# Attention layer and state-space layer, each followed by top-two expert routing

A Trainium2 kernel in raw Bass, and a series of changes to it. Each change is traced through the code, then its result is given.

The kernel runs in phases separated by `nc.all_engine_barrier()`: setup, attention with routing, experts, state space with routing, experts, and a last gather and store. Attention and state space walk over `NPAIR` = 8 pairs of 64-step chunks for both batches, and `Route` normalizes each row, picks two of eight experts, and scatters the row with indirect DMAs into each chosen expert's region of `dram.inputs`. `vector_plan` then lists `NTILE` = 40 tiles of 128 rows, with a start row and an owner each, and turns every token's input row into a row of the compact result buffer, kept in `m.slots`. `experts` loads tile t from its planned row, applies the owner's two-layer network, and stores the result at row `t * P`; `Gather` fetches each token's two results by `m.slots`, weights them by `m.gates`, and adds `m.x`. Within a phase the engines are ordered by named semaphores, mostly one increment per step and pair, and these are cleared when the phase's ExitStack closes.

## The inputs

The reference program's inputs, by name, type and shape:

~~~text
L0_attn_a_x: float32 [2, 1024, 128]
L0_attn_a_Wq: float32 [128, 128]
L0_attn_a_Wk: float32 [128, 128]
L0_attn_a_Wv: float32 [128, 128]
L0_attn_a_Wf: float32 [128, 256]
L0_attn_a_g_norm_w: float32 [32]
L0_attn_a_Wo: float32 [128, 128]
L0_attn_b_log_Lam_real: float32 [64]
L0_attn_b_Lam_imag: float32 [64]
L0_attn_b_B_real: float32 [64, 128]
L0_attn_b_B_imag: float32 [64, 128]
L0_attn_b_C_real: float32 [128, 64]
L0_attn_b_C_imag: float32 [128, 64]
L0_attn_b_D: float32 [128]
L0_attn_b_log_dt: float32 [1]
L0_attn_b_W_out: float32 [128, 128]
L0_attn_b_b_out: float32 [128]
L0_ffn_router_w: float32 [128, 8]
L0_ffn_router_b: float32 [8]
L0_ffn_W1: float32 [8, 128, 512]
L0_ffn_b1: float32 [8, 512]
L0_ffn_W2: float32 [8, 512, 128]
L0_ffn_b2: float32 [8, 128]
~~~

## The kernel

This version passes the check below. Parts that the changes do not touch are left out, as marked.

~~~python
from contextlib import ExitStack
from types import SimpleNamespace
import numpy as np
import concourse.bass as bass
from concourse import mybir
F32 = mybir.dt.float32
F32R = mybir.dt.float32r
U32 = mybir.dt.uint32
I32 = mybir.dt.int32
ALU = mybir.AluOpType
ACT = mybir.ActivationFunctionType
AX_X = mybir.AxisListType.X
P = 128
B = 2
T = 1024
D = 128
H = 4
K = D // H
M = 64
C = 64
NCHUNK = T // C
NPAIR = NCHUNK // 2
GATE_NORM = 8.0
EPS = 1e-5
E = 8
FF = 512
FB = FF // P
N = 64
NTILE = B * T * 2 // P + E
REGION = B * T + P
SPARE = E * REGION - (NTILE - E) * P
ROWS = E * REGION + E * P
LN_MAX = float(2 ** 60)
# ... lines 34 to 36 left out
ROUND = 12582912.0
LEVELS = 10
BIN_AT, ANGLES_AT, MAPS_AT = 4, 17, 44
def constants():
# ... lines 41 to 44 left out
    cols = {
# ... lines 46 to 51 left out
        "experts": np.tile(np.arange(E), (P, 1)),
        "base": np.tile(np.arange(E) * REGION, (P, 1)),
        "tiles": np.tile(np.arange(NTILE), (P, 1)),
        "tile_rows": np.tile(np.arange(NTILE) * P, (P, 1)),
        "powers": np.tile(2.0 ** np.arange(LEVELS), (P, 1)),
# ... lines 57 to 62 left out
    return np.concatenate(list(cols.values()), 1).astype(np.float32), where
def wait(eng, sem, count):
    if isinstance(count, int) and count <= 0:
        return
    eng.wait_ge(sem, count)
def wait_apart(eng, sem, count, reached):
    eng.wait_ge(reached, 1)
    wait(eng, sem, count)
class Pair:
    def __init__(self, n, half, par):
# ... lines 73 to 75 left out
def over_pairs(eng, body):
    body(Pair(0, 0, 0))
    with eng.Fori(0, (NPAIR - 2) // 2) as i:
        body(Pair(i * 2 + 1, i, 1))
        body(Pair(i * 2 + 2, i + 1, 0))
    body(Pair(NPAIR - 1, (NPAIR - 1) // 2, (NPAIR - 1) % 2))
FIRST, LAST = Pair(0, 0, 0), Pair(NPAIR - 1, (NPAIR - 1) // 2, (NPAIR - 1) % 2)
def is_first(pair):
    return isinstance(pair.n, int) and pair.n == 0
def is_last(pair):
    return isinstance(pair.n, int) and pair.n == NPAIR - 1
def named_semaphores(ctx, nc, prefix, names):
    sems = {n: nc.alloc_semaphore(name=prefix + n) for n in names.split()}
    ctx.callback(nc.clear_and_free_semaphores, list(sems.values()))
    return SimpleNamespace(**sems)
def memory(ctx, nc):
    def sb(name, *free, dt=F32):
        return ctx.enter_context(nc.sbuf_tensor(name, [P, *free], dt))
# ... lines 94 to 98 left out
    m.psum = ctx.enter_context(nc.psum_tensor("banks", [P, 8, 512], F32))
# ... lines 100 to 119 left out
    m.w_out = sb("w_out", D)
    m.w_out_t = sb("w_out_t", D)
    m.out_cos = sb("out_cos", D)
    m.out_sin = sb("out_sin", D)
    m.out_x = sb("out_x", D)
    m.d_col = sb("d_col", 1)
    m.b_out = sb("b_out_rows", D)
    m.lam = sb("lam", 4)
    m.mag = sb("mag", P)
    m.cos = sb("cos_table", T)
    m.sin = sb("sin_table", T)
    m.gates = sb("gates", NPAIR * 4)
    m.chosen = sb("chosen", NPAIR * 4)
    m.slot_of = sb("slot_of", NPAIR * 4)
    m.slots = sb("slots", NPAIR * 4, dt=U32)
    m.next_slot = sb("next_slot", E)
    m.plan = sb("plan", 2 * NTILE + E, dt=I32)
    m.zero = sb("zero_rows", D)
    return m
def setup(nc, m, a, dram):
    with ExitStack() as ctx:
        def sb(name, *free, dt=F32):
            return ctx.enter_context(nc.sbuf_tensor(name, [P, *free], dt))
        s = named_semaphores(ctx, nc, "su_", """const_in attn_in x_in expert_in route_in space_in zero zeroed
            g_norm_w dve act pe""")
        th = sb("su_theta", 2)
# ... lines 146 to 156 left out
        def _(sp):
            sp.dma_start(m.const[:], a["constants"]).then_inc(s.const_in, 16)
            for b in range(B):
                sp.dma_start(m.x[C * b:C * b + C, :].rearrange("p (c d) -> p c d", d=D),
                             a["L0_attn_a_x"][b].rearrange("(c t) d -> t c d", t=C)).then_inc(s.x_in, 16)
            for w, (lo, hi) in (("Wf", (0, 256)), ("Wk", (256, 384)), ("Wv", (384, 512))):
                sp.dma_start(m.w_zkv[:, lo:hi], a["L0_attn_a_" + w]).then_inc(s.attn_in, 16)
            sp.dma_start(m.w_q[:], a["L0_attn_a_Wq"]).then_inc(s.attn_in, 16)
            sp.dma_start(m.w_o[:], a["L0_attn_a_Wo"]).then_inc(s.attn_in, 16)
            g = a["L0_attn_a_g_norm_w"].rearrange("(v o) -> v o", o=1)
            for h in range(H):
                sp.dma_start(m.g_norm[K * h:K * h + K, :], g).then_inc(s.attn_in, 16)
            sp.dma_start(m.w_router[:], a["L0_ffn_router_w"]).then_inc(s.route_in, 16)
            sp.dma_start(m.b_router[0:1, :], a["L0_ffn_router_b"].rearrange("(o e) -> o e", o=1)).then_inc(s.route_in, 16)
            sp.dma_start(m.b2[0:E, :], a["L0_ffn_b2"]).then_inc(s.route_in, 16)
            for i, side in enumerate(("real", "imag")):
                half_ = slice(N * i, N * i + N)
                for col, name in ((0, "log_Lam_real"), (1, "Lam_imag")):
                    sp.dma_start(m.lam[half_, col:col + 1],
                                 a["L0_attn_b_" + name].rearrange("(n o) -> n o", o=1)).then_inc(s.space_in, 16)
                sp.dma_start(m.b_in[half_, :], a["L0_attn_b_B_" + side]).then_inc(s.space_in, 16)
                sp.dma_start(m.c_mats[:, half_], a["L0_attn_b_C_" + side]).then_inc(s.space_in, 16)
            sp.dma_start(m.lam[:, 2:3], a["L0_attn_b_log_dt"].partition_broadcast(P)).then_inc(s.space_in, 16)
            sp.dma_start(m.w_out[:], a["L0_attn_b_W_out"]).then_inc(s.space_in, 16)
            sp.dma_start(m.d_col[:], a["L0_attn_b_D"].rearrange("(h o) -> h o", o=1)).then_inc(s.space_in, 16)
            sp.dma_start(m.b_out[:], a["L0_attn_b_b_out"].partition_broadcast(P)).then_inc(s.space_in, 16)
            sp.dma_start(m.w1[:].rearrange("p (e f) -> p e f", e=E),
                         a["L0_ffn_W1"].rearrange("e d f -> d e f")).then_inc(s.expert_in, 16)
            for e in range(E):
                sp.dma_start(m.w2[:, e * FF:(e + 1) * FF].rearrange("f (k d) -> f k d", k=FB),
                             a["L0_ffn_W2"][e].rearrange("(k f) d -> f k d", f=P)).then_inc(s.expert_in, 16)
            sp.dma_start(m.b1[:], a["L0_ffn_b1"].rearrange("e f -> (e f)").partition_broadcast(P)).then_inc(s.expert_in, 16)
            sp.wait_ge(s.zero, 1)
            for rows in dram.inputs:
                for i in range(E):
                    sp.dma_start(rows[E * REGION + i * P:E * REGION + (i + 1) * P, :], m.zero[:]).then_inc(s.zeroed, 16)
            sp.wait_ge(s.zeroed, 16 * E * len(dram.inputs))
            sp.wait_ge(s.x_in, 16 * B)
            sp.wait_ge(s.route_in, 48)
        @block.vector
        def _(dve):
            count = [0]
            def own(ins):
                count[0] += 1
                ins.then_inc(s.dve, 1)
                dve.wait_ge(s.dve, count[0])
            nc.vector.memset(m.zero[:], 0.0).then_inc(s.zero, 1)
            nc.vector.memset(m.mag[:], 1.0)
            nc.vector.memset(m.cos[:, 0:1], 1.0)
# ... lines 206 to 259 left out
        def _(act):
            act.wait_ge(s.space_in, 16 * 12)
            nc.scalar.activation(m.lam[:, 3:4], m.lam[:, 2:3], ACT.Exp).then_inc(s.act, 1)
            nc.scalar.activation(eL[:, 0:1], m.lam[:, 0:1], ACT.Exp).then_inc(s.act, 1)
            act.wait_ge(s.act, 2)
            nc.scalar.mul(eL[:, 0:1], eL[:, 0:1], m.lam[:, 3:4]).then_inc(s.act, 1)
            act.wait_ge(s.act, 3)
            nc.scalar.activation(eL[:, 1:2], eL[:, 0:1], ACT.Exp, scale=-1.0).then_inc(s.act, 1)
            act.wait_ge(s.dve, ANGLES_AT)
            nc.scalar.activation(ws[:], ang[:], ACT.Sin).then_inc(s.act, 1)
            nc.scalar.activation(half[:], ang[:], ACT.Sin, scale=0.5).then_inc(s.act, 1)
        @block.tensor
        def _(pe):
            pe.wait_ge(s.dve, BIN_AT)
            pe.transpose(m.bank[0][:, 0:128], m.b_in[:], m.c["ident"])
            pe.transpose(m.bank[0][:, 128:256], m.w_out[:], m.c["ident"]).then_inc(s.pe, 1)
            pe.wait_ge(s.dve, MAPS_AT)
            pe.matmul(m.bank[1][:, 0:128], m.c_mats[:, 0:128], m.w_out_t[:], start=True, stop=True)
            pe.matmul(m.bank[1][:, 128:256], m.c_mats[:, 128:256], m.w_out_t[:], start=True, stop=True).then_inc(s.pe, 1)
# ... lines 279 to 285 left out
class Route:
    def __init__(self, ctx, nc, m, a, dram, prefix):
        def sb(name, *free, dt=F32):
            return ctx.enter_context(nc.sbuf_tensor(prefix + name, [P, *free], dt))
        self.nc, self.m = nc, m
        self.rows_out = dram.inputs[0] if prefix == "ra_" else dram.inputs[1]
        self.s = named_semaphores(ctx, nc, prefix, """
            stats mv var_eps rstd xn x_t_ps x_t logits_ps logits top index index_f picks marked margin exp_margin
            gate_sum gate1 gates weighed combined c_t_ps c_t bias_ps rank_ps place moved picked slot_f slots
# ... lines 295 to 301 left out
        self.index = sb("index", 2, 8, dt=U32)
        self.index_f = sb("index_f", 2, 2)
        self.picks = sb("picks", 2, 2, E)
        self.marked = sb("marked", 2, E)
# ... lines 306 to 308 left out
        self.gates = sb("gates", 2, 2)
        self.weighed = sb("weighed", 2, 2, E)
        self.combined = sb("combined", 2, E)
        self.c_t = sb("combined_t", 2, P)
        self.place = sb("place", 2, E)
        self.picked = sb("picked", 2, 2, E)
        self.slot_f = sb("slot_f", 4)
        self.slots = [sb(f"slots{i}", 4, dt=U32) for i in range(2)]
        self.count = sb("count", E)
        self.tiles = sb("expert_tiles", E)
        self.tiles_to = sb("tiles_up_to", E)
        self.cmp = sb("compare", NTILE, E)
        self.cmp_row = sb("compare_row", NPAIR * 4, E)
        self.lead = sb("lead", NPAIR * 4)
        self.owner = sb("owner", NTILE)
        self.row = sb("row", NTILE)
        self.spare = sb("spare", NTILE)
    def scattered(self, par):
        return (self.s.scattered0, self.s.scattered1)[par]
    def vector_norm(self, dve, n):
        nc, s, ln = self.nc, self.s, self.ln
        wait_apart(dve, self.x_written, n.n + 1, self.ready)
        for u in range(2):
            ins = nc.vector.bn_stats(ln.stats[:, u, :], self.x_in[n.par][:, u, :])
        ins.then_inc(s.stats, 1)
        wait(dve, s.stats, n.n + 1)
        nc.vector.memset(ln.carrier[:], 0.0)
        for u in range(2):
            nc.vector.bn_aggr(ln.mv[:, u, :], ln.stats[:, u, :]).then_inc(s.mv, 1)
        wait(dve, s.mv, (n.n + 1) * 2)
        nc.vector.tensor_scalar(ln.ve[:], ln.mv[:, :, 1], EPS, None, ALU.add).then_inc(s.var_eps, 1)
    def gpsimd_norm(self, pool, n, minus_half):
        wait(pool, self.s.var_eps, n.n + 1)
        wait(pool, self.s.xn, n.n)
        self.nc.gpsimd.tensor_tensor(self.ln.rstd[:], self.ln.ve[:], minus_half[:, 0, 0:2], ALU.pow).then_inc(self.s.rstd, 1)
    def vector_normed(self, dve, n):
        wait(dve, self.s.rstd, n.n + 1)
# ... lines 346 to 388 left out
    def vector_choose(self, dve, n):
        nc, m, s = self.nc, self.m, self.s
        wait(dve, s.logits_ps, n.n + 1)
        nc.vector.tensor_copy(self.logits[:].rearrange("p u e -> p (u e)"),
                              self.bank[:, 0:2 * E]).then_inc(s.logits, 1)
        wait_apart(dve, s.logits, n.n + 1, self.ready)
        for u in range(2):
            nc.vector.max(self.top[:, u, :], self.logits[:, u, :]).then_inc(s.top, 1)
        wait(dve, s.top, (n.n + 1) * 2)
        nc.vector.tensor_tensor(self.margin[:], self.top[:, :, 1], self.top[:, :, 0], ALU.subtract).then_inc(s.margin, 1)
        for u in range(2):
            nc.vector.max_index(self.index[:, u, :], self.top[:, u, :], self.logits[:, u, :]).then_inc(s.index, 1)
        wait(dve, s.index, (n.n + 1) * 2)
        nc.vector.tensor_copy(self.index_f[:], self.index[:, :, 0:2]).then_inc(s.index_f, 1)
        wait(dve, s.index_f, n.n + 1)
        nc.vector.tensor_tensor(self.picks[:].rearrange("p u k e -> p (u k) e"),
                                m.c["experts"].unsqueeze(1).to_broadcast([P, 4, E]),
                                self.index_f[:].rearrange("p u k -> p (u k)").unsqueeze(2).to_broadcast([P, 4, E]),
                                ALU.is_equal).then_inc(s.picks, 1)
        nc.vector.tensor_copy(m.chosen[:, bass.ds(n.n * 4, 4)], self.index_f[:].rearrange("p u k -> p (u k)"))
        wait(dve, s.picks, n.n + 1)
        nc.vector.tensor_tensor(self.marked[:], self.picks[:, :, 0, :], self.picks[:, :, 1, :], ALU.add).then_inc(s.marked, 1)
        wait(dve, s.exp_margin, n.n + 1)
        nc.vector.tensor_scalar(self.gate_sum[:], self.e_margin[:], 1.0, None, ALU.add).then_inc(s.gate_sum, 1)
        wait(dve, s.gate_sum, n.n + 1)
        nc.vector.reciprocal(self.gates[:, :, 0], self.gate_sum[:]).then_inc(s.gate1, 1)
        wait(dve, s.gate1, n.n + 1)
        nc.vector.tensor_tensor(self.gates[:, :, 1], self.gates[:, :, 0], self.e_margin[:], ALU.mult).then_inc(s.gates, 1)
        wait(dve, s.gates, n.n + 1)
        nc.vector.tensor_tensor(self.weighed[:].rearrange("p u k e -> p (u k) e"),
                                self.picks[:].rearrange("p u k e -> p (u k) e"),
                                self.gates[:].rearrange("p u k -> p (u k)").unsqueeze(2).to_broadcast([P, 4, E]),
                                ALU.mult).then_inc(s.weighed, 1)
        nc.vector.tensor_copy(m.gates[:, bass.ds(n.n * 4, 4)], self.gates[:].rearrange("p u k -> p (u k)"))
        wait(dve, s.weighed, n.n + 1)
        nc.vector.tensor_tensor(self.combined[:], self.weighed[:, :, 0, :], self.weighed[:, :, 1, :], ALU.add).then_inc(s.combined, 1)
    def vector_place(self, dve, n):
        nc, m, s = self.nc, self.m, self.s
        wait(dve, s.rank_ps, n.n + 1)
        nc.vector.tensor_tensor(self.place[:], self.bank[:, 0:2 * E].rearrange("p (u e) -> p u e", u=2),
                                m.next_slot[:].unsqueeze(1).to_broadcast([P, 2, E]), ALU.add).then_inc(s.place, 1)
        wait(dve, s.place, n.n + 1)
        nc.vector.tensor_tensor(m.next_slot[:], m.next_slot[:], self.bank[:, 2 * E:3 * E], ALU.add).then_inc(s.moved, 1)
        wait(dve, s.place, n.n + 1)
        for u in range(2):
            ins = nc.vector.tensor_tensor(self.picked[:, u], self.picks[:, u],
                                          self.place[:, u, :].unsqueeze(1).to_broadcast([P, 2, E]), ALU.mult)
        ins.then_inc(s.picked, 1)
        wait(dve, s.picked, n.n + 1)
        nc.vector.tensor_reduce(self.slot_f[:], self.picked[:].rearrange("p u k e -> p (u k) e"), AX_X,
                                ALU.add).then_inc(s.slot_f, 1)
        wait(dve, s.slot_f, n.n + 1)
        wait(dve, self.scattered(n.par), n.half * 64)
        nc.vector.tensor_copy(self.slots[n.par][:], self.slot_f[:]).then_inc(s.slots, 1)
        nc.vector.tensor_copy(m.slot_of[:, bass.ds(n.n * 4, 4)], self.slot_f[:])
        wait(dve, s.bias_ps, n.n + 1)
        nc.vector.tensor_tensor(m.x[:, bass.ds(n.n * 2 * D, 2 * D)], self.x_in[n.par][:].rearrange("p u d -> p (u d)"),
                                self.bank[:, 0:256], ALU.add).then_inc(s.bias_added, 1)
    def gpsimd_scatter(self, pool, n):
        wait_apart(pool, self.s.slots, n.n + 1, self.ready)
        for u in range(2):
            for k in range(2):
                self.nc.gpsimd.indirect_dma_start(
                    self.rows_out[:, :], bass.IndirectOffsetOnAxis(ap=self.slots[n.par][:, 2 * u + k:2 * u + k + 1], axis=0),
                    self.xn[n.par][:, u, :], None).then_inc(self.scattered(n.par), 16)
    def gpsimd_wait(self, pool):
        for par in range(2):
            pool.wait_ge(self.scattered(par), 64 * (NPAIR // 2))
    def vector_plan(self, dve):
        nc, m, s = self.nc, self.m, self.s
        steps = [0]
        def own(ins):
            steps[0] += 1
            ins.then_inc(s.plan, 1)
            dve.wait_ge(s.plan, steps[0])
        dve.wait_ge(s.moved, NPAIR)
        own(nc.vector.tensor_tensor(self.count[:], m.next_slot[:], m.c["base"], ALU.subtract))
        own(nc.vector.tensor_scalar(self.tiles[:], self.count[:], 1.0 / P, 0.5 - 0.5 / P, ALU.mult, ALU.add))
        own(nc.vector.tensor_scalar(self.tiles[:], self.tiles[:], ROUND, None, ALU.add))
        own(nc.vector.tensor_scalar(self.tiles[:], self.tiles[:], -ROUND, None, ALU.add))
        own(nc.vector.tensor_tensor_scan(self.tiles_to[:], m.c["ones"][:, 0:E], self.tiles[:], 0.0, ALU.mult, ALU.add))
        by_tile = [P, NTILE, E]
        own(nc.vector.tensor_tensor(self.cmp[:], self.tiles_to[:].unsqueeze(1).to_broadcast(by_tile),
                                    m.c["tiles"].unsqueeze(2).to_broadcast(by_tile), ALU.is_le))
        own(nc.vector.tensor_reduce(self.owner[:], self.cmp[:], AX_X, ALU.add))
        own(nc.vector.tensor_tensor(self.tiles[:], self.tiles[:], self.tiles_to[:], ALU.subtract))
        own(nc.vector.scalar_tensor_tensor(self.tiles[:], self.tiles[:], float(P), m.c["base"], ALU.mult, ALU.add))
        own(nc.vector.tensor_tensor(self.cmp[:], self.owner[:].unsqueeze(2).to_broadcast(by_tile),
                                    m.c["experts"].unsqueeze(1).to_broadcast(by_tile), ALU.is_equal))
        own(nc.vector.tensor_tensor(self.cmp[:], self.cmp[:], self.tiles[:].unsqueeze(1).to_broadcast(by_tile), ALU.mult))
        own(nc.vector.tensor_reduce(self.row[:], self.cmp[:], AX_X, ALU.add))
        own(nc.vector.tensor_tensor(self.row[:], self.row[:], m.c["tile_rows"], ALU.add))
        own(nc.vector.tensor_scalar(self.spare[:], self.owner[:], float(E), float(SPARE), ALU.is_equal, ALU.mult))
        own(nc.vector.tensor_tensor(self.row[:], self.row[:], self.spare[:], ALU.add))
        by_row = [P, NPAIR * 4, E]
        own(nc.vector.tensor_tensor(self.cmp_row[:], m.chosen[:].unsqueeze(2).to_broadcast(by_row),
                                    m.c["experts"].unsqueeze(1).to_broadcast(by_row), ALU.is_equal))
        own(nc.vector.tensor_tensor(self.cmp_row[:], self.cmp_row[:], self.tiles[:].unsqueeze(1).to_broadcast(by_row), ALU.mult))
        own(nc.vector.tensor_reduce(self.lead[:], self.cmp_row[:], AX_X, ALU.add))
        nc.vector.tensor_tensor(m.slots[:], m.slot_of[:], self.lead[:], ALU.subtract)
        nc.vector.tensor_copy(m.plan[:, 0:NTILE], self.row[:])
        nc.vector.tensor_scalar(m.plan[:, NTILE:2 * NTILE], self.owner[:], float(E - 1), None, ALU.min)
        nc.vector.tensor_copy(m.plan[:, 2 * NTILE:], m.next_slot[:]).then_inc(s.planned, 1)
    def sync_tails(self, sp):
        sp.wait_ge(self.s.planned, 1)
        for e in range(E):
            row = sp.value_load(self.m.plan[0:1, 2 * NTILE + e:2 * NTILE + e + 1], min_val=e * REGION,
                                max_val=e * REGION + B * T)
            sp.dma_start(self.rows_out[bass.ds(row, P), :], self.m.zero[:]).then_inc(self.s.tails_out, 16)
        sp.wait_ge(self.s.tails_out, 16 * E)
def attention_and_route(nc, m, a, dram):
    with ExitStack() as ctx:
        def sb(name, *free, dt=F32):
            return ctx.enter_context(nc.sbuf_tensor("at_" + name, [P, *free], dt))
        def sb2(name, *free, dt=F32):
            return [sb(f"{name}{i}", *free, dt=dt) for i in range(2)]
        s = named_semaphores(ctx, nc, "at_", """
            stats mv var_eps rstd xn x_t_ps x_t z_ps qk_ps exp_z exp_kqk capped log1 soft ge_ready
# ... lines 507 to 559 left out
        def _(pe):
# ... lines 561 to 692 left out
            def body(n):
# ... lines 694 to 716 left out
                project_out(n)
                wait(pe, s.d_sb, n.n + 2 if not is_last(n) else NPAIR)
            x_transposed(FIRST)
            project(FIRST)
# ... lines 721 to 725 left out
        def _(dve):
# ... lines 727 to 768 left out
            def softplus(n):
                wait(dve, s.log1, n.n + 1)
                nc.vector.scalar_tensor_tensor(soft[:], z_ps[:, :, 0:256], -1.0, exp_z[:], ALU.mult, ALU.max).then_inc(s.soft, 1)
            def slots(n):
                wait(dve, s.decays, n.n + 1)
                wait(dve, s.r_ps, n.n - 1)
# ... lines 775 to 808 left out
            def softmax_in(n):
# ... lines 810 to 812 left out
                wait(dve, s.logits, n.n + 1)
                nc.vector.tensor_reduce(maxes[:].rearrange("p u h -> p (u h)"), flat(logits), AX_X, ALU.max).then_inc(s.maxes, 1)
                wait(dve, s.maxes, n.n + 1)
                nc.vector.tensor_tensor(flat(logits), flat(logits),
                                        maxes[:].rearrange("p u h -> p (u h)").unsqueeze(2).to_broadcast([P, 2 * H, M]),
                                        ALU.subtract).then_inc(s.shifted, 1)
            def softmax_out(n):
                wait(dve, s.probs, n.n + 1)
                nc.vector.tensor_reduce(sums[:].rearrange("p u h -> p (u h)"), flat(probs), AX_X, ALU.add).then_inc(s.sums, 1)
                nc.vector.tensor_tensor(pw[:].rearrange("p u m -> p (u m)"), probs[:].rearrange("p u h m -> p (u h m)"),
                                        e_plus[n.par][:].rearrange("p u m -> p (u m)"), ALU.mult).then_inc(s.pw, 1)
# ... lines 824 to 827 left out
            def out_norm(n):
                wait(dve, s.sums, n.n + 1)
                nc.vector.tensor_tensor(s2[:], sums[:], sums[:], ALU.mult).then_inc(s.s2, 1)
                wait(dve, s.sq, n.n + 1)
                nc.vector.tensor_reduce(ms[:].rearrange("p u h -> p (u h)"), flat(sq), AX_X, ALU.add).then_inc(s.ms, 1)
                wait(dve, s.ms, n.n + 1)
                nc.vector.scalar_tensor_tensor(ms[:], s2[:], EPS, ms[:], ALU.mult, ALU.add).then_inc(s.oe, 1)
# ... lines 835 to 839 left out
            def residual(n):
                wait(dve, s.y_ps, n.n + 1)
                nc.vector.tensor_tensor(x1[n.par][:].rearrange("p u d -> p (u d)"), g_ps[:, 0:256],
                                        m.x[:, bass.ds(n.n * 2 * D, 2 * D)], ALU.add).then_inc(s.x1, 1)
            def body(n):
                if not is_last(n):
# ... lines 846 to 952 left out
            def body(n):
                state_transposed(n, 0)
                slots_transposed(n)
                if not is_last(n):
                    x_transposed(n.step(1))
                state_transposed(n, 1)
                if not is_last(n):
                    exps(n.step(1))
                    log1(n.step(1))
                probabilities(n)
                if not is_first(n):
                    r.scalar(act, n.step(-1), h_ps)
                weights_transposed(n)
                if not is_last(n):
                    spread_q(n.step(1))
                    decays(n.step(1))
                squares(n)
                o_transposed(n)
# ... lines 971 to 979 left out
        def _(pool):
            def input_rstd(n):
                wait(pool, s.var_eps, n.n + 1)
                wait(pool, s.xn, n.n)
                nc.gpsimd.tensor_tensor(ln.rstd[:], ln.ve[:], minus_half[:, 0, 0:2], ALU.pow).then_inc(s.rstd, 1)
            def output_rstd(n):
                wait(pool, s.oe, n.n + 1)
                wait(pool, s.on, n.n)
                nc.gpsimd.tensor_tensor(o_rstd[:], ms[:], minus_half[:], ALU.pow).then_inc(s.o_rstd, 1)
            def body(n):
                if not is_last(n):
                    input_rstd(n.step(1))
                if not is_first(n):
                    r.gpsimd_norm(pool, n.step(-1), minus_half)
                if not is_first(n):
                    r.gpsimd_scatter(pool, n.step(-1))
                output_rstd(n)
            for zeros in (kv[0], kv[1], q_t[0], q_t[1], pt_sb):
                ins = nc.gpsimd.memset(zeros[:], 0.0)
            ins.then_inc(s.zeros_ready, 1)
            pool.wait_ge(s.const_ready, 1)
            pool.wait_ge(s.zeros_ready, 1)
            input_rstd(FIRST)
            over_pairs(pool, body)
            r.gpsimd_norm(pool, LAST, minus_half)
            r.gpsimd_scatter(pool, LAST)
            r.gpsimd_wait(pool)
        @block.sync
        def _(sp):
            r.sync_tails(sp)
_INS = """L0_attn_a_x L0_attn_a_Wq L0_attn_a_Wk L0_attn_a_Wv L0_attn_a_Wf L0_attn_a_g_norm_w L0_attn_a_Wo
# ... lines 1011 to 1013 left out
def experts(nc, m, rows_in, rows_out, prefix):
    AHEAD = 4
    with ExitStack() as ctx:
        def sb(name, *free, dt=F32):
            return ctx.enter_context(nc.sbuf_tensor(prefix + name, [P, *free], dt))
        s = named_semaphores(ctx, nc, prefix, "x_t_ps x_hi x_lo h_ps h_sb ht_ps ht_sb y_ps y_sb "
                             + " ".join(f"rows_in{j} rows_out{j}" for j in range(AHEAD)))
        loaded = [s.rows_in0, s.rows_in1, s.rows_in2, s.rows_in3]
        stored = [s.rows_out0, s.rows_out1, s.rows_out2, s.rows_out3]
        x_in = [sb(f"x_in{j}", D) for j in range(AHEAD)]
        x_hi = [sb(f"x_hi{j}", P, dt=F32R) for j in range(2)]
        x_lo = [sb(f"x_lo{j}", P, dt=F32R) for j in range(2)]
        h = [sb(f"h{j}", FF) for j in range(2)]
        h_t = [sb(f"h_t{j}", FB, P) for j in range(2)]
        y = [sb(f"y{j}", D) for j in range(AHEAD)]
        x_ps, h_ps, ht_ps, y_ps = m.bank[0:2], m.bank[2:4], m.bank[4:6], m.bank[6:8]
        block = ctx.enter_context(nc.Block())
        @block.sync
        def _(sp):
            def load(t, q, j):
                row = sp.value_load(m.plan[0:1, bass.ds(t, 1)], min_val=0, max_val=ROWS - P)
                wait(sp, s.x_t_ps, t - AHEAD + 1)
                sp.dma_start(x_in[j][:], rows_in[bass.ds(row, P), :]).then_inc(loaded[j], 16)
            def store(t, q, j):
                wait(sp, s.y_sb, t + 1)
                sp.dma_start(rows_out[bass.ds(t * P, P), :], y[j][:]).then_inc(stored[j], 16)
            for j in range(AHEAD):
                load(j, 0, j)
            with sp.Fori(0, NTILE // AHEAD - 1) as i:
                for j in range(AHEAD):
                    load(i * AHEAD + (j + AHEAD), i + 1, j)
                    store(i * AHEAD + j, i, j)
            for j in range(AHEAD):
                store(NTILE - AHEAD + j, NTILE // AHEAD - 1, j)
            for j in range(AHEAD):
                sp.wait_ge(stored[j], 16 * (NTILE // AHEAD))
        @block.tensor
        def _(pe):
# ... lines 1052 to 1055 left out
            def hidden(t, j):
                owner = pe.value_load(m.plan[0:1, bass.ds(t + NTILE, 1)], min_val=0, max_val=E - 1)
                wait(pe, s.x_lo, t + 1)
                wait(pe, s.h_sb, t - 1)
# ... lines 1060 to 1098 left out
        def _(dve):
            def x_low(t, j):
                wait(dve, s.x_hi, t + 1)
                wait(dve, s.h_ps, t - 1)
                nc.vector.tensor_tensor(x_lo[j % 2][:], x_ps[j % 2][:, 0:P], x_hi[j % 2][:].bitcast(F32),
                                        ALU.subtract).then_inc(s.x_lo, 1)
            def hidden(t, j):
                owner = dve.value_load(m.plan[0:1, bass.ds(t + NTILE, 1)], min_val=0, max_val=E - 1)
                wait(dve, s.h_ps, t + 1)
                wait(dve, s.ht_ps, t - 1)
                nc.vector.tensor_tensor(h[j % 2][:], h_ps[j % 2], m.b1[:, bass.ds(owner * FF, FF)], ALU.add).then_inc(s.h_sb, 1)
            x_low(0, 0)
            hidden(0, 0)
            x_low(1, 1)
            with dve.Fori(0, NTILE // AHEAD - 1) as i:
                for j in range(AHEAD):
                    hidden(i * AHEAD + j + 1, j + 1)
                    x_low(i * AHEAD + j + 2, j)
            for j in range(AHEAD - 1):
                hidden(NTILE - AHEAD + j + 1, j + 1)
                if j < AHEAD - 2:
                    x_low(NTILE - AHEAD + j + 2, j)
        @block.scalar
        def _(act):
            def x_high(t, j):
                wait(act, s.x_t_ps, t + 1)
                wait(act, s.h_ps, t - 1)
                nc.scalar.copy(x_hi[j % 2][:], x_ps[j % 2][:, 0:P]).then_inc(s.x_hi, 1)
            def hidden_transposed(t, j):
                wait(act, s.ht_ps, t + 1)
                wait(act, s.y_ps, t - 1)
                nc.scalar.activation(h_t[j % 2][:].rearrange("p f t -> p (f t)"), ht_ps[j % 2], ACT.Relu).then_inc(s.ht_sb, 1)
            def result(t, q, j):
                wait(act, s.y_ps, t + 1)
                wait(act, stored[j], q * 16)
                nc.scalar.copy(y[j][:], y_ps[j % 2][:, 0:D]).then_inc(s.y_sb, 1)
            x_high(0, 0)
            x_high(1, 1)
            hidden_transposed(0, 0)
            with act.Fori(0, NTILE // AHEAD - 1) as i:
                for j in range(AHEAD):
                    t = i * AHEAD + j
                    x_high(t + 2, j)
                    result(t, i, j)
                    hidden_transposed(t + 1, j + 1)
            for j in range(AHEAD):
                t = NTILE - AHEAD + j
                if j < 2:
                    x_high(t + 2, j)
                result(t, NTILE // AHEAD - 1, j)
                if j < AHEAD - 1:
                    hidden_transposed(t + 1, j + 1)
class Gather:
    def __init__(self, ctx, nc, m, rows, ready, prefix):
        def sb(name, *free, dt=F32):
            return ctx.enter_context(nc.sbuf_tensor(prefix + name, [P, *free], dt))
        self.nc, self.m, self.rows, self.ready = nc, m, rows, ready
        self.s = named_semaphores(ctx, nc, prefix, "index carried in0 in1 weighed both sum")
        self.index = [sb(f"index{i}", 4, dt=U32) for i in range(2)]
        self.y = [sb(f"y{i}", 4, D) for i in range(2)]
        self.weighed = sb("weighed", 4, D)
        self.both = sb("both", 2, D)
        self.pool_carrier = sb("pool_carrier", 1)
        self.zeros = m.zero[:, 0:1]
        self.carrier = sb("carrier", 1)
    def arrived(self, par):
        return (self.s.in0, self.s.in1)[par]
    def vector_index(self, dve, n):
        if not isinstance(n.n, int) or n.n > 1:
            wait(dve, self.s.weighed, n.n - 1)
            self.nc.vector.memset(self.carrier[:], 0.0)
        self.nc.vector.tensor_copy(self.index[n.par][:], self.m.slots[:, bass.ds(n.n * 4, 4)]).then_inc(self.s.index, 1)
    def gpsimd(self, pool, n):
        wait(pool, self.s.carried, n.n)
        wait(pool, self.s.index, n.n + 1)
        self.nc.gpsimd.tensor_tensor(self.pool_carrier[:], self.zeros, self.zeros, ALU.add).then_inc(self.s.carried, 1)
        for j in range(4):
            self.nc.gpsimd.indirect_dma_start(
                self.y[n.par][:, j, :], None, self.rows[:, :],
                bass.IndirectOffsetOnAxis(ap=self.index[n.par][:, j:j + 1], axis=0)).then_inc(self.arrived(n.par), 16)
    def vector_sum(self, dve, n, out):
        nc, m, s = self.nc, self.m, self.s
        wait(dve, self.arrived(n.par), (n.half + 1) * 64)
        nc.vector.tensor_tensor(self.weighed[:], self.y[n.par][:],
                                m.gates[:, bass.ds(n.n * 4, 4)].unsqueeze(2).to_broadcast([P, 4, D]),
                                ALU.mult).then_inc(s.weighed, 1)
        wait(dve, s.weighed, n.n + 1)
        w = self.weighed[:].rearrange("p (u k) d -> p u k d", k=2)
        nc.vector.tensor_tensor(self.both[:], w[:, :, 0, :], w[:, :, 1, :], ALU.add).then_inc(s.both, 1)
        wait(dve, s.both, n.n + 1)
        nc.vector.tensor_tensor(out, self.both[:].rearrange("p u d -> p (u d)"), m.x[:, bass.ds(n.n * 2 * D, 2 * D)],
                                ALU.add).then_inc(s.sum, 1)
def space_and_route(nc, m, a, dram):
    with ExitStack() as ctx:
        def sb(name, *free, dt=F32):
            return ctx.enter_context(nc.sbuf_tensor("sp_" + name, [P, *free], dt))
# ... lines 1195 to 1213 left out
        def _(pe):
            def body(n):
                wait(pe, s.xn, n.n + 1)
                for u in range(2):
                    mm = pe.transpose(t_ps[:, P * u:P * u + P], xn[:, u, :], m.c["ident"])
                mm.then_inc(s.x_t_ps, 1)
                wait(pe, s.x_t, n.n + 1)
                wait(pe, s.in_sin, n.n)
                x_all = x_t[n.par][:].rearrange("p u t -> p (u t)")
                pe.matmul(in_ps[:, 0:256], m.b_in_t[:], x_all, start=True, stop=True)
                pe.matmul(in_ps[:, 256:512], m.b_in_swap[:], x_all, start=True, stop=True).then_inc(s.in_ps, 1)
                if not is_first(n):
                    r.tensor(pe, n.step(-1), r.bank)
                wait(pe, s.back_sin, n.n + 1)
                wait(pe, s.x3, n.n)
                for u in range(2):
                    out = out_ps[:, D * u:D * u + D]
                    pe.matmul(out, back_cos[:, u].rearrange("s b t -> s (b t)"), m.out_cos[:], start=True, stop=False)
                    pe.matmul(out, back_sin[:, u].rearrange("s b t -> s (b t)"), m.out_sin[:], start=False, stop=False)
                    pe.matmul(out, x_t[n.par][:, u, :], m.out_x[:], start=False, stop=False)
                    mm = pe.matmul(out, m.c["ones"][0:1, :], m.b_out[0:1, :], start=False, stop=True)
                mm.then_inc(s.out_ps, 1)
            over_pairs(pe, body)
            r.tensor(pe, LAST, r.bank)
        @block.vector
        def _(dve):
# ... lines 1240 to 1242 left out
            def start(n):
                g.vector_sum(dve, n, x2[:].rearrange("p u d -> p (u d)"))
                wait(dve, g.s.sum, n.n + 1)
                nc.vector.memset(ln.carrier[:], 0.0)
                for u in range(2):
# ... lines 1248 to 1287 left out
            def body(n):
                if not is_last(n):
                    g.vector_index(dve, n.step(1))
                start(n)
                if not is_first(n):
                    r.vector_norm(dve, n.step(-1))
                    r.vector_normed(dve, n.step(-1))
                recur(n)
                if not is_first(n):
                    r.vector_choose(dve, n.step(-1))
                    r.vector_place(dve, n.step(-1))
                end(n)
# ... lines 1300 to 1310 left out
        def _(act):
            def body(n):
                wait(act, s.x_t_ps, n.n + 1)
                wait(act, s.out_ps, n.n - 1)
                nc.scalar.copy(x_t[n.par][:].rearrange("p u t -> p (u t)"), t_ps[:, 0:256]).then_inc(s.x_t, 1)
                if not is_first(n):
                    r.scalar(act, n.step(-1), r.bank)
            over_pairs(act, body)
            r.scalar(act, LAST, r.bank)
        @block.gpsimd
        def _(pool):
            def body(n):
                if not is_last(n):
                    g.gpsimd(pool, n.step(1))
                wait(pool, s.var_eps, n.n + 1)
                wait(pool, s.xn, n.n)
                nc.gpsimd.tensor_tensor(ln.rstd[:], ln.ve[:], minus_half[:, 0, 0:2], ALU.pow).then_inc(s.rstd, 1)
                if not is_first(n):
                    r.gpsimd_norm(pool, n.step(-1), minus_half)
                    r.gpsimd_scatter(pool, n.step(-1))
            pool.wait_ge(s.const_ready, 1)
            g.gpsimd(pool, FIRST)
            over_pairs(pool, body)
            r.gpsimd_norm(pool, LAST, minus_half)
            r.gpsimd_scatter(pool, LAST)
            r.gpsimd_wait(pool)
            pool.wait_ge(g.s.carried, NPAIR)
        @block.sync
        def _(sp):
            r.sync_tails(sp)
def gather_and_store(nc, m, rows, out):
    with ExitStack() as ctx:
        s = named_semaphores(ctx, nc, "go_", "const_ready out0 out1")
        stored = [s.out0, s.out1]
        g = Gather(ctx, nc, m, rows, s.const_ready, "gb_")
        x4 = [ctx.enter_context(nc.sbuf_tensor(f"go_x4_{i}", [P, 2, D], F32)) for i in range(2)]
        block = ctx.enter_context(nc.Block())
        @block.vector
        def _(dve):
            def body(n):
                if not is_last(n):
                    g.vector_index(dve, n.step(1))
                wait(dve, stored[n.par], n.half * 32)
                g.vector_sum(dve, n, x4[n.par][:].rearrange("p u d -> p (u d)"))
            nc.vector.memset(g.both[:], 0.0).then_inc(s.const_ready, 1)
            dve.wait_ge(s.const_ready, 1)
            g.vector_index(dve, FIRST)
            over_pairs(dve, body)
        @block.gpsimd
        def _(pool):
            def body(n):
                if not is_last(n):
                    g.gpsimd(pool, n.step(1))
            pool.wait_ge(s.const_ready, 1)
            g.gpsimd(pool, FIRST)
            over_pairs(pool, body)
            pool.wait_ge(g.s.carried, NPAIR)
        @block.sync
        def _(sp):
            def body(n):
                wait(sp, g.s.sum, n.n + 1)
                for b in range(B):
                    sp.dma_start(out[b, bass.ds(n.n * 2 * C, 2 * C), :].rearrange("(u t) d -> t u d", u=2),
                                 x4[n.par][C * b:C * b + C]).then_inc(stored[n.par], 16)
            over_pairs(sp, body)
            for par in range(2):
                sp.wait_ge(stored[par], 32 * (NPAIR // 2))
def program(nc, a, out):
    with ExitStack() as ctx:
        m = memory(ctx, nc)
        def rows(name, count):
            return [nc.dram_tensor(f"{name}{i}", (count, D), F32, kind="Internal").ap() for i in range(2)]
        dram = SimpleNamespace(inputs=rows("expert_inputs", ROWS), results=rows("expert_results", NTILE * P))
        setup(nc, m, a, dram)
        nc.all_engine_barrier()
        attention_and_route(nc, m, a, dram)
        nc.all_engine_barrier()
        experts(nc, m, dram.inputs[0], dram.results[0], "ea_")
        nc.all_engine_barrier()
        space_and_route(nc, m, a, dram)
        nc.all_engine_barrier()
        experts(nc, m, dram.inputs[1], dram.results[1], "eb_")
        nc.all_engine_barrier()
        gather_and_store(nc, m, dram.results[1], out)
def kernel(**inputs):
    import concourse.bacc as bacc
# ... lines 1397 to 1399 left out
    for name in [*_INS, "constants"]:
        x = constants()[0] if name == "constants" else np.ascontiguousarray(inputs[name])
        arrays[f"in_{name}_dram"] = x
        args[name] = nc.dram_tensor(f"in_{name}_dram", x.shape, mybir.dt.from_np(x.dtype), kind="ExternalInput").ap()
    out = nc.dram_tensor("out_dram", (B, T, D), F32, kind="ExternalOutput").ap()
# ... lines 1405 to 1408 left out
~~~

## The check

Each version is built for the chip and then run in the instruction-level simulator with its race detector on. The run must end, and the outputs must be finite and agree with the reference within bounds. A version can fail by a data race (a PSUM bank conflict among them), a semaphore race, a deadlock, NaN or inf, wrong values, a read of memory that it has not written, or a refusal by the build. The simulator fills memory that was never written with NaN and refuses most reads of bytes that still belong to an earlier tile.

## Change 1, to the kernel above

~~~diff
--- before.py
+++ after.py
@@ -1153,14 +1153,14 @@
         def sb(name, *free, dt=F32):
             return ctx.enter_context(nc.sbuf_tensor(prefix + name, [P, *free], dt))
         self.nc, self.m, self.rows, self.ready = nc, m, rows, ready
-        self.s = named_semaphores(ctx, nc, prefix, "index carried in0 in1 weighed both sum")
+        self.s = named_semaphores(ctx, nc, prefix, "index in0 in1 weighed both sum")
         self.index = [sb(f"index{i}", 4, dt=U32) for i in range(2)]
         self.y = [sb(f"y{i}", 4, D) for i in range(2)]
         self.weighed = sb("weighed", 4, D)
         self.both = sb("both", 2, D)
+        self.carrier = sb("carrier", 1)
         self.pool_carrier = sb("pool_carrier", 1)
         self.zeros = m.zero[:, 0:1]
-        self.carrier = sb("carrier", 1)
     def arrived(self, par):
         return (self.s.in0, self.s.in1)[par]
     def vector_index(self, dve, n):
@@ -1169,9 +1169,8 @@
             self.nc.vector.memset(self.carrier[:], 0.0)
         self.nc.vector.tensor_copy(self.index[n.par][:], self.m.slots[:, bass.ds(n.n * 4, 4)]).then_inc(self.s.index, 1)
     def gpsimd(self, pool, n):
-        wait(pool, self.s.carried, n.n)
         wait(pool, self.s.index, n.n + 1)
-        self.nc.gpsimd.tensor_tensor(self.pool_carrier[:], self.zeros, self.zeros, ALU.add).then_inc(self.s.carried, 1)
+        wait(pool, self.ready, 1)
         for j in range(4):
             self.nc.gpsimd.indirect_dma_start(
                 self.y[n.par][:, j, :], None, self.rows[:, :],
@@ -1334,7 +1333,6 @@
             r.gpsimd_norm(pool, LAST, minus_half)
             r.gpsimd_scatter(pool, LAST)
             r.gpsimd_wait(pool)
-            pool.wait_ge(g.s.carried, NPAIR)
         @block.sync
         def _(sp):
             r.sync_tails(sp)
@@ -1364,7 +1362,6 @@
             pool.wait_ge(s.const_ready, 1)
             g.gpsimd(pool, FIRST)
             over_pairs(pool, body)
-            pool.wait_ge(g.s.carried, NPAIR)
         @block.sync
         def _(sp):
             def body(n):
~~~

The change deletes the `carried` semaphore, its waits and the `pool_carrier` addition, and has `Gather.gpsimd` wait on `index` and then on `self.ready` before its four indirect loads. Two things are to be checked: whether those two waits hold the loads until `index[n.par]` is written and `y[n.par]` is free, and whether both GpSimd blocks may end without the final wait on `carried`.

`vector_index` writes `self.index[n.par]` with the copy that increments `index`, so pair n brings it to n + 1, the count that `gpsimd` waits for. For n above 1, VectorE first waits for `weighed` to reach n - 1. That is the multiply of pair n - 2, the last reader of `self.y[n.par]`, and it had itself waited for all 64 increments of that pair's loads. Both waits stand ahead of the four loads, and the Trainium skill's DMA page says that the issuing sequencer waits before it dispatches a DMA. The loads therefore meet written indices and a free buffer. `ready` is never lowered inside the phase, so once a wait for 1 has passed, each repeat of it passes too.

With `carried` go its increments as well as its waits, so the clearing has none to outrun. The gathers still increment `in0` and `in1`: four pairs per parity, four loads of 16 each, 256 in all. `vector_sum` for pairs 6 and 7 waits for (3 + 1) * 64 = 256, so VectorE consumes every load's increment. In `space_and_route`, `r.gpsimd_wait(pool)` still covers the scatters.

Verdict: it passes the check.

Result: the version passed the check.

## Change 2, on top of change 1

~~~diff
--- before.py
+++ after.py
@@ -129,8 +129,6 @@
     m.cos = sb("cos_table", T)
     m.sin = sb("sin_table", T)
     m.gates = sb("gates", NPAIR * 4)
-    m.chosen = sb("chosen", NPAIR * 4)
-    m.slot_of = sb("slot_of", NPAIR * 4)
     m.slots = sb("slots", NPAIR * 4, dt=U32)
     m.next_slot = sb("next_slot", E)
     m.plan = sb("plan", 2 * NTILE + E, dt=I32)
@@ -318,8 +316,6 @@
         self.tiles = sb("expert_tiles", E)
         self.tiles_to = sb("tiles_up_to", E)
         self.cmp = sb("compare", NTILE, E)
-        self.cmp_row = sb("compare_row", NPAIR * 4, E)
-        self.lead = sb("lead", NPAIR * 4)
         self.owner = sb("owner", NTILE)
         self.row = sb("row", NTILE)
         self.spare = sb("spare", NTILE)
@@ -405,7 +401,6 @@
                                 m.c["experts"].unsqueeze(1).to_broadcast([P, 4, E]),
                                 self.index_f[:].rearrange("p u k -> p (u k)").unsqueeze(2).to_broadcast([P, 4, E]),
                                 ALU.is_equal).then_inc(s.picks, 1)
-        nc.vector.tensor_copy(m.chosen[:, bass.ds(n.n * 4, 4)], self.index_f[:].rearrange("p u k -> p (u k)"))
         wait(dve, s.picks, n.n + 1)
         nc.vector.tensor_tensor(self.marked[:], self.picks[:, :, 0, :], self.picks[:, :, 1, :], ALU.add).then_inc(s.marked, 1)
         wait(dve, s.exp_margin, n.n + 1)
@@ -440,7 +435,7 @@
         wait(dve, s.slot_f, n.n + 1)
         wait(dve, self.scattered(n.par), n.half * 64)
         nc.vector.tensor_copy(self.slots[n.par][:], self.slot_f[:]).then_inc(s.slots, 1)
-        nc.vector.tensor_copy(m.slot_of[:, bass.ds(n.n * 4, 4)], self.slot_f[:])
+        nc.vector.tensor_copy(m.slots[:, bass.ds(n.n * 4, 4)], self.slot_f[:])
         wait(dve, s.bias_ps, n.n + 1)
         nc.vector.tensor_tensor(m.x[:, bass.ds(n.n * 2 * D, 2 * D)], self.x_in[n.par][:].rearrange("p u d -> p (u d)"),
                                 self.bank[:, 0:256], ALU.add).then_inc(s.bias_added, 1)
@@ -480,12 +475,6 @@
         own(nc.vector.tensor_tensor(self.row[:], self.row[:], m.c["tile_rows"], ALU.add))
         own(nc.vector.tensor_scalar(self.spare[:], self.owner[:], float(E), float(SPARE), ALU.is_equal, ALU.mult))
         own(nc.vector.tensor_tensor(self.row[:], self.row[:], self.spare[:], ALU.add))
-        by_row = [P, NPAIR * 4, E]
-        own(nc.vector.tensor_tensor(self.cmp_row[:], m.chosen[:].unsqueeze(2).to_broadcast(by_row),
-                                    m.c["experts"].unsqueeze(1).to_broadcast(by_row), ALU.is_equal))
-        own(nc.vector.tensor_tensor(self.cmp_row[:], self.cmp_row[:], self.tiles[:].unsqueeze(1).to_broadcast(by_row), ALU.mult))
-        own(nc.vector.tensor_reduce(self.lead[:], self.cmp_row[:], AX_X, ALU.add))
-        nc.vector.tensor_tensor(m.slots[:], m.slot_of[:], self.lead[:], ALU.subtract)
         nc.vector.tensor_copy(m.plan[:, 0:NTILE], self.row[:])
         nc.vector.tensor_scalar(m.plan[:, NTILE:2 * NTILE], self.owner[:], float(E - 1), None, ALU.min)
         nc.vector.tensor_copy(m.plan[:, 2 * NTILE:], m.next_slot[:]).then_inc(s.planned, 1)
@@ -1035,8 +1024,9 @@
                 wait(sp, s.x_t_ps, t - AHEAD + 1)
                 sp.dma_start(x_in[j][:], rows_in[bass.ds(row, P), :]).then_inc(loaded[j], 16)
             def store(t, q, j):
+                row = sp.value_load(m.plan[0:1, bass.ds(t, 1)], min_val=0, max_val=ROWS - P)
                 wait(sp, s.y_sb, t + 1)
-                sp.dma_start(rows_out[bass.ds(t * P, P), :], y[j][:]).then_inc(stored[j], 16)
+                sp.dma_start(rows_out[bass.ds(row, P), :], y[j][:]).then_inc(stored[j], 16)
             for j in range(AHEAD):
                 load(j, 0, j)
             with sp.Fori(0, NTILE // AHEAD - 1) as i:
@@ -1170,7 +1160,7 @@
         self.nc.vector.tensor_copy(self.index[n.par][:], self.m.slots[:, bass.ds(n.n * 4, 4)]).then_inc(self.s.index, 1)
     def gpsimd(self, pool, n):
         wait(pool, self.s.index, n.n + 1)
-        wait(pool, self.ready, 1)
+        self.nc.gpsimd.tensor_tensor(self.pool_carrier[:], self.zeros, self.zeros, ALU.add)
         for j in range(4):
             self.nc.gpsimd.indirect_dma_start(
                 self.y[n.par][:, j, :], None, self.rows[:, :],
@@ -1375,9 +1365,9 @@
 def program(nc, a, out):
     with ExitStack() as ctx:
         m = memory(ctx, nc)
-        def rows(name, count):
-            return [nc.dram_tensor(f"{name}{i}", (count, D), F32, kind="Internal").ap() for i in range(2)]
-        dram = SimpleNamespace(inputs=rows("expert_inputs", ROWS), results=rows("expert_results", NTILE * P))
+        def rows(name):
+            return [nc.dram_tensor(f"{name}{i}", (ROWS, D), F32, kind="Internal").ap() for i in range(2)]
+        dram = SimpleNamespace(inputs=rows("expert_inputs"), results=rows("expert_results"))
         setup(nc, m, a, dram)
         nc.all_engine_barrier()
         attention_and_route(nc, m, a, dram)
~~~

The change stores expert results at their input rows, writes `m.slots` directly in `vector_place`, deletes the renumbering, and replaces the `self.ready` wait in `Gather.gpsimd` with an addition into `pool_carrier`. Two things are to be checked: whether every row that `m.slots` names is one that `store` writes for that token, and whether successive writes of `pool_carrier` are ordered without a semaphore.

`gpsimd_scatter` puts a token's row at the row number in `slot_f`, and `vector_place` now copies the same number into `m.slots`. `load` and `store` both read `m.plan[0:1, bass.ds(t, 1)]`, so the result of input row r lands at result row r, and both buffers now have `ROWS` = 18432 rows. An expert gets at most 2048 rows, 16 tiles, inside its region of 2176. A tile without owner starts at `t * P` + 13312, and for t from 32 to 39 that is 17408 to 18304, past every region. Each row that `m.slots` names is written by `store` for that token.

In `space_and_route`, `g.gpsimd(pool, FIRST)` and then pair 0's `body` each write `self.pool_carrier[:]`, and the addition increments nothing. Before the second write Pool waits only for `index` to reach 2, which VectorE supplies for pair 1 without waiting on Pool. The Trainium skill's GPSIMD page says that a Pool instruction does not wait for its predecessor's completion, so the second write races with the first. A chip would only write zeros twice, unread.

Verdict: it fails with a data race.

Result: the version failed with a data race.

~~~text
RaceCondition: Single-core race (core 0)
WRITE(ga_pool_carrier) without proper synchronization with prior op WRITE(ga_pool_carrier) which is Pool instruction #67, but this WRITE is only synchronized with Pool instructions through #66.
Prior Instruction I-4099 :  PL TensorTensor wait:S[ga_index]>=1 out=[dt.float32@ga_pool_carrier_set:[[1, 128], [1, 1]]] in=[dt.float32@zero_rows_set:[[128, 128], [1, 1]], dt.float32@zero_rows_set:[[128, 128], [1, 1]]] op=AluOpType.add 
Current Instruction I-4113 :  PL TensorTensor wait:S[ga_index]>=2 out=[dt.float32@ga_pool_carrier_set:[[1, 128], [1, 1]]] in=[dt.float32@zero_rows_set:[[128, 128], [1, 1]], dt.float32@zero_rows_set:[[128, 128], [1, 1]]] op=AluOpType.add 
~~~

## Change 3, to the kernel above

This one passes the check and is taken as given; later changes start from it.

~~~diff
--- before.py
+++ after.py
@@ -1364,7 +1364,6 @@
             pool.wait_ge(s.const_ready, 1)
             g.gpsimd(pool, FIRST)
             over_pairs(pool, body)
-            pool.wait_ge(g.s.carried, NPAIR)
         @block.sync
         def _(sp):
             def body(n):
@@ -1378,9 +1377,9 @@
 def program(nc, a, out):
     with ExitStack() as ctx:
         m = memory(ctx, nc)
-        def rows(name, count):
-            return [nc.dram_tensor(f"{name}{i}", (count, D), F32, kind="Internal").ap() for i in range(2)]
-        dram = SimpleNamespace(inputs=rows("expert_inputs", ROWS), results=rows("expert_results", NTILE * P))
+        def rows(name):
+            return [nc.dram_tensor(f"{name}{i}", (ROWS, D), F32, kind="Internal").ap() for i in range(2)]
+        dram = SimpleNamespace(inputs=rows("expert_inputs"), results=rows("expert_results"))
         setup(nc, m, a, dram)
         nc.all_engine_barrier()
         attention_and_route(nc, m, a, dram)
~~~

## Change 4, on top of change 3

~~~diff
--- before.py
+++ after.py
@@ -318,8 +318,6 @@
         self.tiles = sb("expert_tiles", E)
         self.tiles_to = sb("tiles_up_to", E)
         self.cmp = sb("compare", NTILE, E)
-        self.cmp_row = sb("compare_row", NPAIR * 4, E)
-        self.lead = sb("lead", NPAIR * 4)
         self.owner = sb("owner", NTILE)
         self.row = sb("row", NTILE)
         self.spare = sb("spare", NTILE)
@@ -480,12 +478,6 @@
         own(nc.vector.tensor_tensor(self.row[:], self.row[:], m.c["tile_rows"], ALU.add))
         own(nc.vector.tensor_scalar(self.spare[:], self.owner[:], float(E), float(SPARE), ALU.is_equal, ALU.mult))
         own(nc.vector.tensor_tensor(self.row[:], self.row[:], self.spare[:], ALU.add))
-        by_row = [P, NPAIR * 4, E]
-        own(nc.vector.tensor_tensor(self.cmp_row[:], m.chosen[:].unsqueeze(2).to_broadcast(by_row),
-                                    m.c["experts"].unsqueeze(1).to_broadcast(by_row), ALU.is_equal))
-        own(nc.vector.tensor_tensor(self.cmp_row[:], self.cmp_row[:], self.tiles[:].unsqueeze(1).to_broadcast(by_row), ALU.mult))
-        own(nc.vector.tensor_reduce(self.lead[:], self.cmp_row[:], AX_X, ALU.add))
-        nc.vector.tensor_tensor(m.slots[:], m.slot_of[:], self.lead[:], ALU.subtract)
         nc.vector.tensor_copy(m.plan[:, 0:NTILE], self.row[:])
         nc.vector.tensor_scalar(m.plan[:, NTILE:2 * NTILE], self.owner[:], float(E - 1), None, ALU.min)
         nc.vector.tensor_copy(m.plan[:, 2 * NTILE:], m.next_slot[:]).then_inc(s.planned, 1)
~~~

The change removes `cmp_row` and `lead` from `Route`, together with the `vector_plan` steps that use them and write `m.slots`. Two things are to be checked: whether `m.slots` has been written by the time `vector_index` copies it, and whether the rows that the gathers take from `dram.results` are those that `store` writes at `t * P`.

`vector_place` writes each pair's row numbers to `self.slots[n.par]` for the scatter and to `m.slot_of`. In the version it starts from, `vector_plan` subtracts `lead` from `m.slot_of` into `m.slots[:]`, all 32 columns. The diff deletes that line, so `m.slot_of` and `m.chosen` are still filled but lose these readers, and `m.slots` is only allocated. The first experts phase takes its rows from `m.plan` and goes through. In `space_and_route`, `vector_index` for pair 0 then copies columns 0 to 3 of `m.slots` into `self.index[0]`, and those columns hold nothing written. The read of uninitialized memory happens at that copy.

On the store side, `store` still writes tile t at `bass.ds(t * P, P)`, which is 40 * 128 = 5120 rows of a buffer that has 18432. The deleted `lead` was `base` less 128 rows for each tile of earlier experts, the amount that turns an input row into a row of that compact layout. No step performs that conversion now, which is a second fault, but it concerns the gathers, and they wait for `index`, which is incremented only by the copy that already fails.

Verdict: it reads memory that it has not written, or goes out of bounds.

Result: the version read memory that it had not written, or went out of bounds.

~~~text
RuntimeError: Attempt to read data for sbuf tensor slots (id: 39) accessed memory that's uninitialized
~~~
